# A change to a kernel

A Trainium2 kernel in Tile. Each change is traced through the code before it is run; then its result is given, and at the end why.

## The inputs

From the reference program:

~~~python
kernel_name = 'mk_gnn_preln_d1_gnn_r8_42dbf4'
_drawn_inputs = setup_inputs
def setup_inputs(seed: int=0):
    np.random.seed(seed)
    _w = jnp.asarray
    def _rec_inputs():
        import jax
        import jax.numpy as jnp
        _gk = jax.random.key(seed)
        x = -0.0003713 + 1 * jax.random.normal(jax.random.fold_in(_gk, 1), (12500, 128), jnp.float32)
        src = jax.random.randint(jax.random.fold_in(_gk, 2), (200000,), 0, 12500, jnp.int32)
        dst = jax.random.randint(jax.random.fold_in(_gk, 3), (200000,), 0, 12500, jnp.int32)
        _o = jnp.argsort(dst, stable=True)
        src = src[_o]
        dst = dst[_o]
        edge_weight = jax.random.uniform(jax.random.fold_in(_gk, 12), (200000,), jnp.float32, 0.0, 0.999999)
        return (x, src, dst, edge_weight)
    x, src, dst, edge_weight = _rec_inputs()
    def _L0_gnn_setup():
        import jax
        import jax.numpy as jnp
        import numpy as np
        N = 12500
        D = 128
        M = 200000
        TOPK = 16
        DECAY_LAMBDA = 1.0
        key = jax.random.key(seed)
        ks = jax.random.split(key, 7)
        scale = 1.0 / np.sqrt(D)
        return {'node_feats': jax.random.normal(ks[0], (N, D), jnp.float32), 'edge_index': jax.random.randint(ks[1], (2, M), 0, N, dtype=jnp.int64), 'edge_dt': jax.random.uniform(ks[2], (M,), jnp.float32), 'W_self': jax.random.normal(ks[3], (D, D), jnp.float32) * scale, 'W_msg': jax.random.normal(ks[4], (D, D), jnp.float32) * scale, 'W_Q': jax.random.normal(ks[5], (D, D), jnp.float32) * scale, 'W_K': jax.random.normal(ks[6], (D, D), jnp.float32) * scale}
    _L0_gnn_all = _L0_gnn_setup()
    _L0_gnn_in = {k: v for k, v in _L0_gnn_all.items() if k in ('W_self', 'W_msg', 'W_Q', 'W_K')}
    del _L0_gnn_all
    return {'x': x, 'src': src, 'dst': dst, 'edge_weight': edge_weight, 'L0_gnn_W_self': _L0_gnn_in['W_self'], 'L0_gnn_W_msg': _L0_gnn_in['W_msg'], 'L0_gnn_W_Q': _L0_gnn_in['W_Q'], 'L0_gnn_W_K': _L0_gnn_in['W_K']}
def setup_inputs(seed=0):
    import zlib
    import numpy as np
    out = dict(_drawn_inputs(seed))
    spreads = {}
    factors = {}
    for name, (base, spread) in spreads.items():
        noise = np.random.default_rng([zlib.crc32(name.encode()), seed]).standard_normal(out[name].shape)
        drawn = base * np.exp(spread * noise) if base else spread * noise
        out[name] = jnp.asarray(drawn.astype(out[name].dtype))
    for name, factor in factors.items():
        out[name] = (out[name] * factor).astype(out[name].dtype)
    return out
~~~

## The kernel

This version passes the check below. Parts that the changes do not touch are left out, as marked.

~~~python
import math
from contextlib import ExitStack
import concourse.bass as bass
import concourse.tile as tile
from concourse import mybir
from concourse.bass import ds
from concourse.masks import make_identity
from concourse._compat import with_exitstack
F32 = mybir.dt.float32
BF16 = mybir.dt.bfloat16
I32 = mybir.dt.int32
U32 = mybir.dt.uint32
U8 = mybir.dt.uint8
AF = mybir.ActivationFunctionType
# ... lines 15 to 20 stand in the diff
EPS = 1e-5
NEG = -(2.0 ** 120)
FLOOR = -(2.0 ** 119)
GC = 12
NQ = 4
QC = GC // NQ
QN = P // NQ
SQ = 32
HALO = 64
QE = QC * P
HW = QE + HALO
WB = -(-HW // P)
CPR = 14
GPR = 2
MID = QN // 2 - 1
# ... lines 36 to 44 stand in the diff
    return ap.unsqueeze(2).to_broadcast([ap.shape[0], ap.shape[1], n])
def upper(ap):
    return ap.bitcast(BF16).rearrange("p (n two) -> p n two", two=2)[:, :, 1]
@with_exitstack
def gnn_layer(
# ... lines 50 to 56 left out
    w_msg: bass.AP,
    w_q: bass.AP,
    w_k: bass.AP,
    out: bass.AP,
):
# ... lines 62 to 74 stand in the diff
    RR = -(-CH // CPR)
    RF = M // RW
    REM = M - RF * RW
    assert RR <= P and RF > 1 and (REM == 0 or REM >= P)
    CW = max(GC * (G + 1), RR * CPR)
    DW = GPR * GC * P
    DR = -(-G // GPR)
    DL = HALO + DW + P
    DF = M // DW
# ... lines 84 to 105 stand in the diff
    a_qk = const.tile([P, P], F32, name="a_qk")
    wselfT = const.tile([P, P], F32, name="wselfT")
# ... lines 108 to 115 stand in the diff
    own = [min(GC, CH - GC * g) for g in range(G)]
# ... lines 117 to 123 stand in the diff
                in_offset=bass.IndirectOffsetOnAxis(ap=index(j), axis=0))
        return d
    AT_ONCE = 32
# ... lines 127 to 129 left out
    def gathers_begun(n, behind=None):
        for _ in range(n):
            g, j = begun.pop(0)
            d = gather(g, j, j + 1, lambda j: idx_all[:, GC * g + j:GC * g + j + 1], x if g < RAW else h_tab)
            if behind is not None:
                tc.add_manual_dep(d.ins, behind.ins.name, SYNC, reason="behind a step of the beginning")
    def mm(*args, **how):
        pe["last"] = nc.tensor.matmul(*args, **how)
    def turn(*args):
        pe["last"] = nc.tensor.transpose(*args)
    def gather_behind(g, j):
        if j < own[g]:
            d = gather(g, j, j + 1, lambda j: idx_all[:, GC * g + j:GC * g + j + 1])
            tc.add_manual_dep(d.ins, pe["last"].ins.name, SYNC, reason="behind a product")
    def row_stats(pool, rows, n, name, between=lambda: None):
        st = pool.tile([rows.shape[0], n, 6], F32, bufs=1, name=f"st{name}")
        for t in range(n):
            if t == 3:
                between()
            nc.vector.bn_stats(st[:, t, :], rows[:, t, :])
        (m0, v0), (m1, v1) = ((st[:, :, k], st[:, :, k + 1]) for k in (1, 4))
        sm = pool.tile([rows.shape[0], n], F32, bufs=1, name=f"sm{name}")
        dm = pool.tile([rows.shape[0], n], F32, bufs=1, name=f"dm{name}")
        rs = pool.tile([rows.shape[0], n], F32, bufs=1, name=f"rs{name}")
        nc.vector.tensor_sub(dm, m0, m1)
        nc.vector.tensor_add(sm, m0, m1)
        nc.vector.scalar_tensor_tensor(dm, dm, D / 4.0, dm, op0=OP.mult, op1=OP.mult)
        nc.vector.tensor_add(rs, v0, v1)
        nc.vector.tensor_add(rs, rs, dm)
        nc.vector.tensor_scalar(rs, rs, 1.0 / D, EPS, op0=OP.mult, op1=OP.add)
        nc.scalar.sqrt(rs, rs)
        return rs, sm
    norms = []
    def normed(rows, n0, n1, rs, sm):
        if n0 == 0:
            nc.vector.reciprocal(rs, rs)
            nc.vector.scalar_tensor_tensor(sm, sm, -0.5, rs, op0=OP.mult, op1=OP.mult)
        for t in range(n0, n1):
            norms.append(nc.scalar.activation(rows[:, t, :], rows[:, t, :], AF.Relu, bias=sm[:, t:t + 1],
                                              scale=rs[:, t:t + 1]))
            n = len(norms)
            if 9 <= n <= HT and n % 3 == 0:
                gathers_begun(1, norms[-1])
    def raw_stats(g):
# ... lines 174 to 180 stand in the diff
    HP = largest_divisor(N, P)
    HT = N // HP
    sizes, left = [], HT
    for n in (5, 10, 20, 25, 25, 15):
        sizes.append(min(n, left))
        left -= sizes[-1]
    sizes = [n for n in sizes + [left] if n]
    cuts = [(a, b) for a, b in ((0, HP - HP % 16), (HP - HP % 16, HP)) if a < b]
    by_part = lambda a: a[0:N, :].rearrange("(p t) d -> p t d", t=HT)
    with tc.tile_pool(name="edges", bufs=1) as ep, ExitStack() as stage:
# ... lines 191 to 201 stand in the diff
            return [(p, q) for p, q in ((a, m), (m, b)) if p < q]
        def load_rows(t, a):
            for p0, p1 in sixteens(0, RF):
                nc.sync.dma_start(t[p0:p1, 0:RW], a[p0 * RW:p1 * RW].rearrange("(p c) -> p c", c=RW))
            if REM:
                nc.sync.dma_start(t[RF:RF + 1, 0:REM], a[RF * RW:M].rearrange("(p c) -> p c", p=1))
                nc.sync.dma_start(t[RF:RF + 1, REM:RW], a[0:RW - REM].rearrange("(p c) -> p c", p=1))
        def to_columns(rows, lo, put):
            for j0 in range(0, CPR, 4):
                j1 = min(j0 + 4, CPR)
                pt = bank("t", 2)
                for j in range(j0, j1):
                    nc.tensor.transpose(pt[:, (j - j0) * RR:(j - j0 + 1) * RR],
                                        rows[:, lo + j * P:lo + (j + 1) * P], ident[0:RR, 0:RR])
                put(lambda t: t[:, j0:j1, :],
                    pt[:, 0:(j1 - j0) * RR].rearrange("e (j p) -> e j p", p=RR))
        load_rows(src_r, src)
        nc.sync.dma_start(b_i[:, 1:UV], bass.AP(dst.tensor, dst.offset + QE - 1, [[QE, 1], [QE, UV - 1]]))
        make_identity(nc, ident)
        nc.gpsimd.iota(nvec, pattern=[[0, 1]], base=0, channel_multiplier=1,
# ... lines 222 to 227 stand in the diff
                nc.sync.dma_start(dst_r[p0:p1, :],
                                  bass.AP(dst.tensor, dst.offset + p0 * DW - HALO, [[DW, p1 - p0], [1, DL]]))
            nc.sync.dma_start(dst_r[DK:DK + 1, 0:HALO + M - DK * DW],
                              dst[DK * DW - HALO:M].rearrange("(p c) -> p c", p=1))
        xs, t = [], 0
        for i, n in enumerate(sizes):
            xg = prep.tile([HP, n, D], F32, name=f"xg{i}")
            for a, b in cuts:
# ... lines 236 to 258 stand in the diff
        nc.vector.tensor_copy(src_f[:, 4 * P:], src_r[:, 4 * P:RW])
# ... lines 260 to 272 stand in the diff
        dst_f = dst_r.bitcast(F32)
        near = m_r[:, :, 0, :]
        def lanes_made():
            for t in qh:
# ... lines 277 to 286 left out
            nc.vector.tensor_scalar(mid, nmod, -float(MID), None, op0=OP.add)
            of_part = form[:, 0:2 * NQ].rearrange("p (k c) -> p k c", c=2)
            nc.vector.tensor_scalar(of_part[:, :, 0], lane, mid, 2.0 * BIG, op0=OP.mult, op1=OP.mult)
            nc.vector.tensor_scalar(of_part[:, :, 1], lane, -BIG, None, op0=OP.mult)
# ... lines 291 to 303 stand in the diff
                c = HALO + QE * w
                nc.vector.tensor_scalar(near[:, w, :], dst_f[:, c:c + HW], dst_f[:, c - 1:c], float(MID + 1),
                                        op0=OP.subtract, op1=OP.subtract)
# ... lines 307 to 313 left out
        for i in range(len(xs)):
            if i + 1 < len(xs):
                stat[i + 1] = row_stats(prep, xs[i + 1][2], sizes[i + 1], f"x{i + 1}", lambda: between(i))
            else:
# ... lines 318 to 323 stand in the diff
        pw = bank("m", 2)
        nc.tensor.matmul(pw[:, 0:P], lhsT=ws[0], rhs=ws[1], start=True, stop=True)
        nc.tensor.transpose(pw[:, P:2 * P], ws[2], ident)
        nc.tensor.transpose(pw[:, 2 * P:3 * P], ws[3], ident)
        raw_normed(0)
        nc.scalar.mul(a_qk, pw[:, 0:P], 1.0 / math.sqrt(D))
        nc.scalar.copy(wselfT, pw[:, P:2 * P])
        nc.scalar.copy(wmsgT, pw[:, 2 * P:3 * P])
# ... lines 332 to 343 stand in the diff
                                       op0=OP.add, op1=OP.is_gt, accum_out=fell)
        spill = ep.tile([DR, NW], F32, name="spill")
        ends_at = lambda c: dst_f[:, c:c + DW - QE + 1:QE]
        c = HALO + QE
# ... lines 348 to 372 stand in the diff
        total = rows_pool.tile([1, 1], F32, name="total")
        nc.vector.tensor_reduce(total, pb[0:1, 0:4], axis=AX.X, op=OP.add)
        nc.vector.tensor_scalar(any_i, total, 1.0, None, op0=OP.min)
        nc.vector.tensor_scalar(uns, pb[0:1, 1:2], 1.0, None, op0=OP.min)
    later += [all_checked]
    def to_out(pool, po, hT_cols, agg, rden, x_t):
        agn = pool.tile([P, D], F32, name="agn")
        nc.scalar.activation(agn, agg, AF.Copy, scale=rden)
        nc.tensor.transpose(po[:, 0:P], agn, ident)
        aggT = pool.tile([P, P], F32, name="aggT")
# ... lines 383 to 388 left out
    def softmax_rest(pool, v16):
# ... lines 390 to 395 left out
        nc.scalar.activation(e16, v16, AF.Exp, bias=nm, accum_out=den)
        rden = pool.tile([P, 1], F32, name="rden")
        nc.vector.tensor_scalar(rden, den, 0.25, None, op0=OP.max)
# ... lines 399 to 440 stand in the diff
                    T[g]["hd"] = win.tile([P, GC, D], F32, name="hd", bufs=2)
# ... lines 442 to 452 stand in the diff
                a, b = SQ * (k // 4), SQ * (k % 4)
# ... lines 454 to 476 stand in the diff
            T[g]["v16"] = v16 = win.tile([P, TOPK], F32, name="v16")
            T[g]["nm"] = nm = win.tile([P, 1], F32, name="nm")
            nc.vector.max(v16[:, 0:8], ps)
            nc.vector.tensor_scalar(nm, v16[:, 0:1], CUT, -1.0, op0=OP.max, op1=OP.mult)
        def first_out(g):
            T[g]["rest"] = rest = win.tile([P, HW], F32, name="rest")
            nc.vector.match_replace(rest, T[g]["v16"][:, 0:8], T[g]["ps"][:, 0:HW], LOW)
        def second(g):
            nc.vector.max(T[g]["v16"][:, 8:16], T[g]["rest"])
        def second_out(g):
            nc.vector.match_replace(T[g]["rest"], T[g]["v16"][:, 8:16], T[g]["rest"], LOW)
        def exps(g):
            ps = T[g]["ps"][:, 0:HW]
            nc.scalar.activation(ps, ps, AF.Exp, bias=T[g]["nm"])
        def weights(g):
            T[g]["den"] = den = win.tile([P, 1], F32, name="den")
# ... lines 493 to 686 stand in the diff
    GP = largest_divisor(M // GR, P)
    GE = GR * GP
    NCHUNK = M // GE
    NB = NT + 1
    assert NCHUNK * GE == M and NB <= P
    with tc.tile_pool(name="gen", bufs=1) as gen, tc.If(nc.values_load(
            any_i[0:1, 0:1], min_val=0, max_val=1,
            skip_runtime_bounds_check_because="0 or 1") > 0):
        iot = gen.tile([P, TOPK + GE], F32, name="iot")
        nc.gpsimd.iota(iot, pattern=[[1, TOPK + GE]], base=0, channel_multiplier=0,
                       allow_small_or_imprecise_dtypes=True)
# ... lines 698 to 705 left out
        nc.gpsimd.iota(nid_g, pattern=[[P, NT]], base=0, channel_multiplier=1,
                       allow_small_or_imprecise_dtypes=True)
# ... lines 708 to 710 left out
        CP = largest_divisor(M, P)
# ... lines 712 to 716 left out
        count = gen.tile([CP, NB], F32, name="gcount")
# ... lines 718 to 720 left out
        pb = bank("m", 2)
        nc.tensor.matmul(pb[0:1, 0:NB], lhsT=ones[0:CP, :], rhs=count, start=True, stop=True)
        row = gen.tile([1, 4, NT + 1], F32, name="grow")
# ... lines 724 to 726 left out
        nc.vector.tensor_scalar(spread, uns, float(NCHUNK), 1.0, op0=OP.mult, op1=OP.add)
# ... lines 728 to 732 left out
        nc.vector.tensor_scalar(chi, chi, float(NCHUNK), None, op0=OP.min)
# ... lines 734 to 749 left out
        def chunk(k):
            k = nc.s_assert_within(k, 0, NCHUNK - 1,
                                   skip_runtime_bounds_check_because="the loop ends at NCHUNK or before")
# ... lines 753 to 762 left out
            hs = gen.tile([GP, GR, D], F32, name="ghs")
            nc.sync.dma_start(hs, h_edges[ds(k * GE, GE), :].rearrange("(c p) d -> p c d", p=GP))
            pt = bank("t", 2)
            for c in range(GR):
                nc.scalar.activation(hs[:, c, :], hs[:, c, :], AF.Copy, scale=dec[:, c:c + 1])
# ... lines 768 to 774 stand in the diff
            nc.vector.tensor_add(cand[:, TOPK:], ps[:, 0:GE], mask)
            nc.vector.tensor_copy(csrc[:, TOPK:], srcb)
# ... lines 777 to 791 left out
        def known(field, T, most, engines=None):
            more = {} if engines is None else {"engines": engines}
            return nc.values_load(rows_i[0:1, field, ds(T, 1)], min_val=0, max_val=most,
                                  skip_runtime_bounds_check_because="clamped above", **more)
        with tc.For_i(0, NT, 1) as T:
            n0 = known(0, T, N - P)
            nc.vector.tensor_copy(nid_t, nid_g[:, ds(T, 1)])
            h_r = gen.tile([P, D], F32, name="gh_r")
# ... lines 800 to 829 left out
def kernel(**inputs):
# ... lines 831 to 837 left out
    for name in _INS:
        a = _np.ascontiguousarray(inputs[name])
        arrays[f"in_{name}_dram"] = a
        args.append(nc.dram_tensor(f"in_{name}_dram", a.shape, _mybir.dt.from_np(a.dtype), kind="ExternalInput").ap())
    shape = arrays["in_x_dram"].shape
    args.append(nc.dram_tensor("out_0_dram", shape, F32, kind="ExternalOutput").ap())
# ... lines 844 to 847 left out
~~~

## The check

Each version is built for the chip and then run in the instruction-level simulator with its race detector on. The run must end, and the outputs must be finite and agree with the reference within bounds. A version can fail by a data race, a semaphore race, a deadlock, NaN or inf, wrong values, a read of memory that it has not written, or a refusal by the build. The simulator fills memory that was never written with NaN and refuses most reads of bytes that still belong to an earlier tile. Tile gives a tile its slot at its first write; tiles of one tag take their slots in the order in which the code first writes them, while other ready work may be reordered; a deadlock over slots is found when the kernel is built. The race detector takes semaphore waits and drains, with what follows from them, as order. Queue order serves between TensorE's matmuls and transposes, except in the row-tile case below; on another engine it does not order a compute instruction's write after an earlier compute instruction's read, whatever the distance. It also counts as data races, when nothing orders them, two engines on one PSUM bank and 32-partition quadrant, reads included; two matmuls from different row tiles of one tiling mode into one bank and quadrant; and two Pool instructions in which different Q7 cores both read or both write the same 16 partitions, the cores being counted from each operand's start partition. A wait on an engine's compute instruction covers its earlier compute instructions. Most reads of SBUF or PSUM bytes last written under another tensor's name are refused, padding included.

## Change 1, to the kernel above

~~~diff
--- before.py
+++ after.py
@@ -15,6 +15,7 @@
 OP = mybir.AluOpType
 AX = mybir.AxisListType
 SP = mybir.EngineType.SP
+ACT = mybir.EngineType.Activation
 PSUM = bass.MemoryType.PSUM
 P = 128
 TOPK = 16
@@ -36,9 +37,14 @@
 BIG = 2.0 ** 110
 CUT = -(2.0 ** 109)
 LOW = -(2.0 ** 126)
-TAIL = 3
-XT = 1024
 RAW = 5
+HB = 10
+SG = 2
+BN = 512
+BT = BN // P
+REACH = 64
+MQ = REACH + QN // 2
+MA = 2 * REACH + QN
 def largest_divisor(n, most):
     return max(d for d in range(1, most + 1) if n % d == 0)
 def bc(ap, n):
@@ -62,13 +68,15 @@
     nc = tc.nc
     N, D = x.shape
     (M,) = src.shape
-    assert D == P and N >= XT and M < 1 << 24
+    assert D == P and N >= BN and M < 1 << 24
     NT = -(-N // P)
     LAST = N - (NT - 1) * P
     CH = -(-M // P)
     G = -(-CH // GC)
-    assert G > TAIL + 2
-    U, TU = NQ * G, NQ * TAIL
+    U = NQ * G
+    NL = N * QE // M
+    assert NL * M == N * QE
+    NB = -(-N // BN)
     assert (CH - GC * (G - 1)) % QC == 0
     UV = -(-M // QE)
     RW = CPR * P
@@ -84,22 +92,22 @@
     DK = DF if M > DF * DW else DF - 1
     NW = GPR * NQ
     assert DR <= P and DK > 1 and DK * DW + P <= M and DK == DR - 1
+    RG = 4
+    assert DR * GPR % RG == 0
     const = ctx.enter_context(tc.tile_pool(name="const", bufs=1))
     dram = ctx.enter_context(tc.tile_pool(name="dram", bufs=1, space=bass.MemoryType.DRAM))
     psum = ctx.enter_context(tc.tile_pool(name="psum", bufs=1, space=PSUM))
-    h_tab = dram.tile([N + P, D], F32, name="h_tab")
-    x_end = dram.tile([XT + P, D], F32, name="x_end")
+    h_tab = dram.tile([N, D], F32, name="h_tab")
     m_rows = dram.tile([DR * GPR, NQ * 2 * HW], BF16, name="m_rows")
     h_edges = dram.tile([M, D], F32, name="h_edges")
     def bank(tag, bufs):
         return psum.tile([P, 512], F32, tag=tag, bufs=bufs, name=tag)
     ident = const.tile([P, P], F32, name="ident")
     ones = const.tile([P, 1], F32, name="ones")
-    quarters = const.tile([1, NQ, P], F32, name="quarters")
     nvec = const.tile([P, 1], F32, name="nvec")
     nmod = const.tile([P, 1], F32, name="nmod")
     apart = const.tile([2 * NQ + 1, P], BF16, name="apart")
-    rels = [const.tile([2 * NQ + 1, HW], BF16, name=f"rels{i}") for i in range(2)]
+    rels = [const.tile([2 * NQ + 1, RG * HW], BF16, name=f"rels{i}") for i in range(2)]
     qh = [const.tile([P, NQ * (P + QN)], F32, name=f"qh{i}") for i in range(3)]
     wt = [const.tile([P, WB * P], F32, name=f"wt{i}") for i in range(2)]
     wT = [const.tile([P, WB * P], F32, name=f"wT{i}") for i in range(2)]
@@ -108,8 +116,7 @@
     wmsgT = const.tile([P, P], F32, name="wmsgT")
     idx_all = const.tile([P, CW], I32, name="idx_all")
     dec_all = const.tile([P, CW], F32, name="dec_all")
-    idxo = const.tile([P, TAIL], I32, name="idxo")
-    row_i = const.tile([1, 2, U], I32, name="row_i")
+    row_i = const.tile([1, U], I32, name="row_i")
     any_i = const.tile([1, 1], I32, name="any_i")
     uns = const.tile([1, 1], F32, name="uns")
     rows_pool = ctx.enter_context(tc.tile_pool(name="rows", bufs=1))
@@ -117,7 +124,7 @@
     T = [{} for _ in range(G)]
     def gather(g, j0, j1, index, table=h_tab):
         if j0 == 0:
-            T[g]["hs"] = rows_pool.tile([P, GC, D], F32, name="hs", bufs=8)
+            T[g]["hs"] = rows_pool.tile([P, GC, D], F32, name="hs", bufs=HB)
         for j in range(j0, j1):
             d = nc.gpsimd.indirect_dma_start(
                 out=T[g]["hs"][:, j, :], out_offset=None, in_=table[0:N, :],
@@ -174,7 +181,21 @@
         T[g]["raw"] = row_stats(rows_pool, T[g]["hs"], own[g], f"r{g % 2}")
     def raw_normed(g):
         normed(T[g]["hs"], 0, own[g], *T[g]["raw"])
-    zpad = rows_pool.tile([P, D], F32, name="zpad")
+    B = [{} for _ in range(NB)]
+    tiles_of = lambda b: -(-(min(N, BN * (b + 1)) - BN * b) // P)
+    def block_loaded(into, table, b):
+        n = min(N, BN * (b + 1)) - BN * b
+        full = n // P
+        if full:
+            nc.sync.dma_start(into[:, 0:full, :],
+                              table[BN * b:BN * b + P * full, :].rearrange("(t p) d -> p t d", p=P))
+        if n > P * full:
+            nc.sync.dma_start(into[0:n - P * full, full, :], table[BN * b + P * full:BN * b + n, :])
+    def load_h(b, table=h_tab):
+        B[b]["hb"] = hb = rows_pool.tile([P, BT, D], F32, name="hb", bufs=2)
+        if BN * (b + 1) > N:
+            nc.vector.memset(hb, 0.0)
+        block_loaded(hb, table, b)
     later = []
     order = ctx.enter_context(ExitStack())
     order.enter_context(tc.manual_schedule())
@@ -191,11 +212,12 @@
         prep = stage.enter_context(tc.tile_pool(name="prep", bufs=1))
         src_r = ep.tile([RR, RW], I32, name="src_r")
         dst_r = ep.tile([DR, DL], I32, name="dst_r")
-        ew_r = ep.tile([RR, RW], F32, name="ew_r")
+        ew_r = src_r.bitcast(F32)
         m_r = ep.tile([DR, NW, 2, HW], BF16, name="m_r")
         b_i = ep.tile([1, U], I32, name="b_i")
         bad = ep.tile([P, 4], F32, name="bad")
-        row = ep.tile([1, 4, U + 1], F32, name="row")
+        row = ep.tile([1, 2, U + 1], F32, name="row")
+        line = ep.tile([1, UV], F32, name="line")
         ws = [ep.tile([P, P], F32, name=f"w{k}_sb") for k in range(4)]
         def sixteens(a, b):
             m = b - (b - a) % 16
@@ -222,6 +244,8 @@
                        allow_small_or_imprecise_dtypes=True)
         nc.gpsimd.iota(dst_r, pattern=[[1, DL]], base=1 << 21, channel_multiplier=0)
         nc.gpsimd.memset(dst_r[0:1, 0:HALO], -1)
+        nc.gpsimd.iota(line, pattern=[[NL, UV]], base=0, channel_multiplier=0,
+                       allow_small_or_imprecise_dtypes=True)
         def load_dst():
             nc.sync.dma_start(dst_r[0:1, HALO:DL], dst[0:DW + P].rearrange("(p c) -> p c", p=1))
             for p0, p1 in sixteens(1, DK):
@@ -236,23 +260,18 @@
                 nc.sync.dma_start(xg[a:b], by_part(x)[a:b, t:t + n, :])
             xs.append((t, n, xg))
             t += n
+            if i == 2:
+                load_h(0, x)
             if i == 3:
                 load_dst()
-            if i == 4:
-                load_rows(ew_r, ew)
         for t, w in zip(ws, (w_q, w_k, w_self, w_msg)):
             nc.sync.dma_start(t, w)
         nc.vector.memset(ones, 1.0)
-        nc.vector.memset(quarters, 0.0)
-        for k in range(NQ):
-            nc.vector.memset(quarters[:, k, QN * k:QN * (k + 1)], 1.0)
         for t in rels:
             nc.vector.memset(t, 1.0)
-        nc.vector.memset(zpad, 0.0)
         nc.vector.memset(bad, 0.0)
         nc.vector.memset(row, 0.0)
         nc.vector.memset(row[:, 0, UV:U + 1], float(N))
-        nc.vector.memset(row_i[:, 1, :], 0)
         nc.vector.memset(dec_all[:, RR * CPR:CW], 0.0)
         src_f = src_r.bitcast(F32)[:, 0:RW]
         nc.vector.tensor_copy(src_f[:, 0:4 * P], src_r[:, 0:4 * P])
@@ -260,13 +279,14 @@
         by_chunk = lambda t: t[:, 0:RR * CPR].rearrange("e (p j) -> e j p", j=CPR)
         to_columns(src_f, 0, lambda at, p: nc.vector.tensor_copy(at(by_chunk(idx_all)), p))
         gathers_begun(12)
+        load_rows(ew_r, ew)
         stat = {0: row_stats(prep, xs[0][2], sizes[0], "x0")}
         def finish(i):
             t0, n, xg = xs[i]
             normed(xg, 0, n, *stat[i])
             for a, b in cuts:
                 nc.sync.dma_start(by_part(h_tab)[a:b, t0:t0 + n, :], xg[a:b])
-        first, used, count = row[:, 0, 0:U], row[:, 1, 0:U], row[:, 2, 0:U]
+        first, count = row[:, 0, 0:U], row[:, 1, 0:U]
         side = ep.tile([P, NQ + 1], F32, name="side")
         lane = ep.tile([P, NQ], F32, name="lane")
         form = ep.tile([P, 2 * NQ + 1], F32, name="form")
@@ -291,13 +311,9 @@
             nc.vector.scalar_tensor_tensor(form[:, 2 * NQ:2 * NQ + 1], mid, -BIG, mid, op0=OP.mult, op1=OP.mult)
         def firsts_made():
             nc.vector.tensor_scalar(row[:, 0, 1:UV], b_i[:, 1:UV], 1.0, None, op0=OP.add)
-            nc.vector.tensor_copy(used, first)
             nc.vector.tensor_sub(count, row[:, 0, 1:U + 1], first)
-            nc.vector.tensor_scalar(row[:, 1, 0:U - TU], row[:, 0, 0:U - TU], float(N - QN), None, op0=OP.min)
-            nc.vector.tensor_copy(row_i[:, 0, :], used)
-            nc.vector.tensor_scalar(row[:, 3, 0:TU], row[:, 0, U - TU:U], float(-(N - XT)), 0.0,
-                                    op0=OP.add, op1=OP.max)
-            nc.vector.tensor_copy(row_i[:, 1, U - TU:U], row[:, 3, 0:TU])
+            nc.vector.tensor_copy(row_i, first)
+            nc.vector.tensor_sub(line, row[:, 0, 0:UV], line)
         def nears_begun():
             nc.vector.tensor_copy(dst_f, dst_r)
             for w in range(NW):
@@ -318,6 +334,7 @@
                 raw_stats(0)
                 finish(i)
         gathers_begun(len(begun), norms[-1])
+        block0 = row_stats(rows_pool, B[0]["hb"], BT, "b0")
         raw_stats(1)
         nc.scalar.activation(m_r[:, :, 1, :], near, AF.Square)
         nc.sync.dma_start(m_rows.rearrange("(r g) c -> r (g c)", g=GPR), m_r.rearrange("r w k c -> r (w k c)"))
@@ -332,12 +349,11 @@
         pb = bank("m", 2)
         nc.tensor.transpose(pb[0:2 * NQ + 1, 0:P], form, ident)
         nc.scalar.copy(apart, pb[0:2 * NQ + 1, 0:P])
-        for k, of in enumerate((used, count)):
-            ends = of[:, U - TU:U].rearrange("o (t h) -> o h t", h=NQ)
-            for h in range(NQ):
-                nc.tensor.matmul(pb[:, P + TAIL * k:P + TAIL * (k + 1)], lhsT=quarters[:, h, :], rhs=ends[:, h, :],
-                                 start=(h == 0), stop=(h == NQ - 1))
+        normed(B[0]["hb"], 0, BT, *block0)
         raw_normed(1)
+        decays = []
+        to_columns(ew_r, 0, lambda at, p: decays.append(
+            nc.scalar.activation(at(by_chunk(dec_all)), p, AF.Exp, scale=-1.0)))
         fell = ep.tile([DR, 1], F32, name="fell")
         drops = src_r.bitcast(BF16)[0:DR, 0:DW]
         nc.vector.scalar_tensor_tensor(drops, dst_f[:, HALO - 1:HALO - 1 + DW], 0.0, dst_f[:, HALO:HALO + DW],
@@ -348,25 +364,15 @@
         nc.vector.tensor_tensor(spill, ends_at(c - 1), ends_at(c + HALO), op=OP.is_equal)
         nc.vector.tensor_reduce(bad[0:DR, 2:3], spill, axis=AX.X, op=OP.add)
         nc.vector.tensor_copy(bad[0:DR, 1:2], fell)
-        bb = rows_pool.tile([P, 2, TAIL], F32, name="bb")
-        nc.vector.tensor_copy(bb, pb[:, P:P + 2 * TAIL].rearrange("p (a g) -> p a g", a=2))
-        decays = []
-        to_columns(ew_r, 0, lambda at, p: decays.append(
-            nc.scalar.activation(at(by_chunk(dec_all)), p, AF.Exp, scale=-1.0)))
         flags = ep.tile([1, 4], F32, name="flags")
         nc.vector.tensor_reduce(flags[:, 0:1], count, axis=AX.X, op=OP.max)
         nc.vector.tensor_scalar(flags[:, 0:1], flags[:, 0:1], float(QN - 1), None, op0=OP.is_gt)
-        nc.vector.tensor_scalar(flags[:, 1:2], row[:, 0, U - TU:U - TU + 1], float(N - XT), None, op0=OP.is_lt)
-        nc.vector.tensor_scalar(flags[:, 2:3], row[:, 0, U - TU - 1:U - TU], float(N - QN), None, op0=OP.is_gt)
-        nc.vector.tensor_reduce(bad[0:1, 3:4], flags[:, 0:3], axis=AX.X, op=OP.add)
+        nc.vector.tensor_tensor(line, line, line, op=OP.mult)
+        nc.vector.tensor_reduce(flags[:, 1:2], line, axis=AX.X, op=OP.max)
+        nc.vector.tensor_scalar(flags[:, 1:2], flags[:, 1:2], (REACH + 0.5) ** 2, None, op0=OP.is_gt)
+        nc.vector.tensor_reduce(bad[0:1, 3:4], flags[:, 0:2], axis=AX.X, op=OP.add)
         badc = rows_pool.tile([P, 4], F32, name="badc")
         nc.vector.tensor_copy(badc, bad)
-        t0 = ep.tile([P, TAIL], F32, name="t0")
-        t1 = ep.tile([P, TAIL], F32, name="t1")
-        nc.vector.tensor_scalar(t0, bb[:, 1, :], nmod, float(1 << 20), op0=OP.is_le, op1=OP.mult)
-        nc.vector.tensor_scalar(t1, bb[:, 0, :], nmod, None, op0=OP.add)
-        nc.vector.tensor_add(t1, t1, t0)
-        nc.vector.tensor_copy(idxo, t1)
     def all_checked():
         pb = bank("t", 2)
         nc.tensor.matmul(pb[0:1, 0:4], lhsT=ones, rhs=badc, start=True, stop=True)
@@ -399,42 +405,55 @@
         nc.vector.reciprocal(rden, rden)
         return top, e16, rden
     with tc.tile_pool(name="win", bufs=2) as win:
-        po = bank("o", 1)
-        def starts(g, row, n, most):
+        starts = {}
+        def starts_known(g):
+            n = min(SG, G - g)
+            valid = min(NQ * n, UV - NQ * g)
             _, found = nc.values_load_multi_w_load_instructions(
-                row_i[0:1, row, NQ * g:NQ * (g + n)], engines=[SP], min_val=0, max_val=most,
-                skip_runtime_bounds_check_because="clamped above")
+                row_i[0:1, NQ * g:NQ * g + valid], engines=[ACT], min_val=0, max_val=N,
+                skip_runtime_bounds_check_because="nodes' numbers")
             for k, st in enumerate(found):
-                T[g + k // NQ]["start", row, k % NQ] = st
-        def load_nodes(g):
-            k = G - TAIL
-            if g < k and g % 2 == 0:
-                starts(g, 0, min(2, k - g), N - QN)
-            if g >= k and (g - k) % 2 == 0:
-                starts(g, 0, min(2, G - g), N)
-            T[g]["h_r"] = rows_pool.tile([P, D], F32, name="h_r", bufs=3)
-            for h in range(NQ):
-                nc.sync.dma_start(T[g]["h_r"][QN * h:QN * (h + 1), :], h_tab[ds(T[g]["start", 0, h], QN), :])
-        def load_x(g):
-            k = G - TAIL
-            if g >= k and (g - k) % 2 == 0:
-                starts(g, 1, min(2, G - g), XT)
-            T[g]["x_t"] = rows_pool.tile([P, D], F32, name="x_t", bufs=6)
-            for h in range(NQ):
-                rows = x[ds(T[g]["start", 0, h], QN), :] if g < k else x_end[ds(T[g]["start", 1, h], QN), :]
-                nc.sync.dma_start(T[g]["x_t"][QN * h:QN * (h + 1), :], rows)
+                starts[NQ * g + k] = st
+        def at_window(u, base, cols):
+            st = nc.s_assert_within(starts[u] - base, 0, cols - QN, skip_runtime_bounds_check_because="told by line")
+            return ds(st, QN)
+        windows = lambda g: own[g] // QC
+        def h_turned(b):
+            B[b]["ph"] = po = bank("o", 2)
+            for t in range(tiles_of(b)):
+                turn(po[:, t * P:(t + 1) * P], B[b]["hb"][:, t, :], ident)
+        def h_out(b):
+            n = tiles_of(b) * P
+            B[b]["hT"] = win.tile([P, BN], F32, name="hT", bufs=4)
+            nc.scalar.copy(B[b]["hT"][:, 0:n], B[b]["ph"][:, 0:n])
+        def q_made(b):
+            n = tiles_of(b) * P
+            B[b]["pq"] = po = bank("o", 2)
+            mm(po[:, 0:n], lhsT=a_qk, rhs=B[b]["hT"][:, 0:n], start=True, stop=True)
+        def q_window(b):
+            if "q" not in B[b]:
+                B[b]["q"] = win.tile([P, MQ + BN + MQ], F32, name="qw", bufs=4)
+            return B[b]["q"]
+        def q_out(b):
+            n = tiles_of(b) * P
+            po = B[b]["pq"]
+            nc.scalar.copy(q_window(b)[:, MQ:MQ + n], po[:, 0:n])
+            if b:
+                nc.scalar.copy(q_window(b - 1)[:, MQ + BN:], po[:, 0:MQ])
+            if b + 1 < NB:
+                nc.scalar.copy(q_window(b + 1)[:, 0:MQ], po[:, BN - MQ:BN])
+        def placed(g):
+            if g % SG == 0:
+                starts_known(g)
+            for h in range(windows(g)):
+                u = NQ * g + h
+                b = (NL * u + QN // 2) // BN
+                nc.scalar.copy(qh[g % 3][:, (P + QN) * h:(P + QN) * h + QN],
+                               B[b]["q"][:, at_window(u, BN * b - MQ, MQ + BN + MQ)])
         def load_rels(g):
-            nc.sync.dma_start(rels[g % 2][0:2 * NQ, :], m_rows[g, :].rearrange("(k c) -> k c", k=2 * NQ))
-        def h_turned(g):
-            turn(po[:, 0:P], T[g]["h_r"], ident)
-        def h_out(g):
-            T[g]["hT"] = win.tile([P, P], F32, name="hT", bufs=7)
-            nc.scalar.copy(T[g]["hT"], po[:, 0:P])
-        def q_made(g):
-            mm(po[:, P:2 * P], lhsT=a_qk, rhs=T[g]["hT"], start=True, stop=True)
-        def q_out(g):
-            nc.scalar.copy(qh[g % 3].rearrange("d (h n) -> d h n", h=NQ)[:, :, 0:QN],
-                           po[:, P:2 * P].rearrange("d (h n) -> d h n", h=NQ))
+            if g % RG == 0:
+                nc.sync.dma_start(rels[g // RG % 2][0:2 * NQ, :].rearrange("k (g c) -> k g c", g=RG),
+                                  m_rows[g:g + RG, :].rearrange("g (k c) -> k g c", k=2 * NQ))
         def scaled(g, *js):
             for j in js:
                 if j == 0:
@@ -442,11 +461,13 @@
                 if j < own[g]:
                     nc.scalar.activation(T[g]["hd"][:, j, :], T[g]["hs"][:, j, :], AF.Copy,
                                          scale=dec_all[:, GC * g + j:GC * g + j + 1])
+        def turned_begun(g):
+            T[g]["hdT"] = win.tile([P, GC * P + HALO], F32, name="hdT", bufs=3)
+            if g == G - 1:
+                nc.vector.memset(T[g]["hdT"][:, own[g] * P:own[g] * P + HALO], 0.0)
         def edges_turned(g, *ks):
             if 0 in ks:
-                T[g]["hdT"] = win.tile([P, GC * P + HALO], F32, name="hdT", bufs=2)
-                if g == G - 1:
-                    nc.vector.memset(T[g]["hdT"][:, own[g] * P:own[g] * P + HALO], 0.0)
+                turned_begun(g)
             n = own[g]
             into = T[g]["hdT"][:, 0:n * P].rearrange("p (c e) -> p c e", e=P)
             for k in ks:
@@ -454,23 +475,21 @@
                 nc.vector.transpose(into[b:b + SQ, :, a:a + SQ], T[g]["hd"][a:a + SQ, 0:n, b:b + SQ])
         def edges_by_turns(g, c):
             if c == 0:
-                T[g]["hdT"] = win.tile([P, GC * P + HALO], F32, name="hdT", bufs=2)
-                if g == G - 1:
-                    nc.vector.memset(T[g]["hdT"][:, own[g] * P:own[g] * P + HALO], 0.0)
+                turned_begun(g)
             n = min(4, own[g] - c)
             pt = bank("t", 2)
             for k in range(n):
                 turn(pt[:, k * P:(k + 1) * P], T[g]["hd"][:, c + k, :], ident)
-            nc.vector.tensor_copy(T[g]["hdT"][:, c * P:(c + n) * P], pt[:, 0:n * P])
+            (nc.scalar.copy if c == 4 else nc.vector.tensor_copy)(T[g]["hdT"][:, c * P:(c + n) * P], pt[:, 0:n * P])
         def edges_over(g):
-            nc.scalar.copy(T[g - 1]["hdT"][:, GC * P:], T[g]["hdT"][:, 0:HALO])
-        windows = lambda g: own[g] // QC
-        def nodes_apart(g):
+            if g:
+                nc.scalar.copy(T[g - 1]["hdT"][:, GC * P:], T[g]["hdT"][:, 0:HALO])
+        def scores(g):
             T[g]["ps"] = ps = bank("s", 2)
-            mm(ps[:, 0:HW], lhsT=apart, rhs=rels[g % 2], start=True, stop=False)
-        def scores(g, h):
-            if h < windows(g):
-                mm(T[g]["ps"][:, 0:HW], lhsT=qh[g % 3][:, P * h:P * (h + 1)],
+            r = rels[g // RG % 2][:, HW * (g % RG):HW * (g % RG + 1)]
+            mm(ps[:, 0:HW], lhsT=apart, rhs=r, start=True, stop=False)
+            for h in range(windows(g)):
+                mm(ps[:, 0:HW], lhsT=qh[g % 3][:, P * h:P * (h + 1)],
                    rhs=T[g]["hdT"][:, QE * h:QE * h + HW], start=False, stop=(h == windows(g) - 1))
         def best_begun(g):
             ps = T[g]["ps"][:, 0:HW]
@@ -493,194 +512,234 @@
             nc.vector.scalar_tensor_tensor(wt[g % 2][:, 0:HW], T[g]["rest"], LOW, T[g]["ps"][:, 0:HW],
                                            op0=OP.is_equal, op1=OP.mult, accum_out=den)
         def one_over_sum(g):
-            T[g]["rden"] = rden = win.tile([P, 1], F32, name="rden", bufs=4)
+            T[g]["rden"] = rden = win.tile([P, 1], F32, name="rden")
             nc.vector.tensor_scalar(rden, T[g]["den"], 0.25, None, op0=OP.max)
             nc.vector.reciprocal(rden, rden)
+        def shares(g):
+            T[g]["diag"] = win.tile([P, P], F32, name="diag")
+            nc.scalar.activation(T[g]["diag"], ident, AF.Copy, scale=T[g]["rden"])
         def weights_turned(g):
             T[g]["pw"] = pw = bank("t", 2)
             for k in range(WB):
-                turn(pw[:, k * P:(k + 1) * P], wt[g % 2][:, k * P:(k + 1) * P], ident)
+                mm(pw[:, k * P:(k + 1) * P], lhsT=wt[g % 2][:, k * P:(k + 1) * P], rhs=T[g]["diag"],
+                   start=True, stop=True)
         def weights_out(g):
             nc.scalar.copy(wT[g % 2], T[g]["pw"])
-        def sums(g, *ks):
-            n = windows(g)
-            rows = T[g]["hs"].rearrange("p (h c) d -> p h c d", c=QC)
-            for k in ks:
-                if k == 0:
-                    T[g]["pa"] = bank("m", 2)
-                into = T[g]["pa"].rearrange("p (h d) -> p h d", d=P)
-                w = wT[g % 2][:, k * P:(k + 1) * P]
-                if k < QC:
-                    mm(into[:, 0:n, :], lhsT=w, rhs=rows[:, 0:n, k, :], start=(k == 0), stop=(k == QC - 1 and n < NQ))
-                elif n == NQ:
-                    mm(into[:, 0:n - 1, :], lhsT=w[0:HALO, :], rhs=rows[0:HALO, 1:n, 0, :], start=False, stop=False)
-                    mm(into[:, n - 1, :], lhsT=w[0:HALO, :], rhs=T[g + 1]["hs"][0:HALO, 0, :], start=False, stop=True)
+        def sums(g):
+            T[g]["pa"] = pa = bank("m", 2)
+            for h in range(windows(g)):
+                over = QC * (h + 1) < own[g] or g + 1 < G
+                for k in range(QC + over):
+                    j, n = QC * h + k, P if k < QC else HALO
+                    rows = T[g]["hs"][0:n, j, :] if j < own[g] else T[g + 1]["hs"][0:n, 0, :]
+                    mm(pa[:, QN * h:QN * (h + 1)], lhsT=rows, rhs=wT[g % 2][0:n, k * P + QN * h:k * P + QN * (h + 1)],
+                       start=(k == 0), stop=(k == QC + over - 1))
         def sums_out(g):
-            pa = T[g]["pa"]
-            T[g]["agn"] = agn = win.tile([P, D], F32, name="agn")
             for h in range(windows(g)):
-                r = slice(QN * h, QN * (h + 1))
-                nc.scalar.activation(agn[r, :], pa[r, h * P:(h + 1) * P], AF.Copy, scale=T[g]["rden"][r, :])
-            for h in range(windows(g), NQ):
-                nc.vector.memset(agn[QN * h:QN * (h + 1), :], 0.0)
-        def agg_turned(g):
-            turn(po[:, 3 * P:4 * P], T[g]["agn"], ident)
-        def agg_out(g):
-            T[g]["aggT"] = win.tile([P, P], F32, name="aggT")
-            nc.scalar.copy(T[g]["aggT"], po[:, 3 * P:4 * P])
-        def products(g):
-            mm(po[:, 2 * P:3 * P], lhsT=T[g]["hT"], rhs=wselfT, start=True, stop=False)
-            mm(po[:, 2 * P:3 * P], lhsT=T[g]["aggT"], rhs=wmsgT, start=False, stop=True)
-        def output(g):
-            T[g]["o"] = o = win.tile([P, D], F32, name="o", bufs=4)
-            nc.vector.scalar_tensor_tensor(o, po[:, 2 * P:3 * P], 0.0, T[g]["x_t"], op0=OP.max, op1=OP.add)
-        def store(g, h):
-            if g < G - TAIL:
-                nc.sync.dma_start(out[ds(T[g]["start", 0, h], QN), :], T[g]["o"][QN * h:QN * (h + 1), :])
-            elif h == NQ - 1:
-                k = g - (G - TAIL)
-                nc.gpsimd.indirect_dma_start(
-                    out=out[:, :], out_offset=bass.IndirectOffsetOnAxis(ap=idxo[:, k:k + 1], axis=0),
-                    in_=T[g]["o"], in_offset=None, bounds_check=N - 1, oob_is_err=False)
+                u = NQ * g + h
+                for b in range(NB):
+                    if BN * b - REACH - QN < NL * u < BN * (b + 1) + REACH:
+                        if "sum" not in B[b]:
+                            B[b]["sum"] = win.tile([P, MA + BN + MA], F32, name="sum", bufs=3)
+                            if b == NB - 1:
+                                nc.vector.memset(B[b]["sum"], 0.0)
+                        nc.scalar.copy(B[b]["sum"][:, at_window(u, BN * b - MA, MA + BN + MA)],
+                                       T[g]["pa"][:, QN * h:QN * (h + 1)])
+        def load_x(b):
+            B[b]["x"] = xb = win.tile([P, BT, D], F32, name="xb")
+            if BN * (b + 1) > N:
+                nc.vector.memset(xb, 0.0)
+            block_loaded(xb, x, b)
+        def products(b):
+            B[b]["po"] = po = bank("o", 2)
+            for t in range(tiles_of(b)):
+                c = slice(t * P, (t + 1) * P)
+                mm(po[:, c], lhsT=B[b]["hT"][:, c], rhs=wselfT, start=True, stop=False)
+                mm(po[:, c], lhsT=B[b]["sum"][:, MA + t * P:MA + (t + 1) * P], rhs=wmsgT, start=False, stop=True)
+        def output(b):
+            n = tiles_of(b)
+            B[b]["o"] = o = win.tile([P, BT, D], F32, name="o")
+            nc.vector.scalar_tensor_tensor(o[:, 0:n, :], B[b]["po"][:, 0:n * P].rearrange("p (t d) -> p t d", d=D), 0.0,
+                                           B[b]["x"][:, 0:n, :], op0=OP.max, op1=OP.add)
+        def store(b):
+            o = B[b]["o"]
+            n = min(N, BN * (b + 1)) - BN * b
+            full = n // P
+            if full:
+                nc.sync.dma_start(out[BN * b:BN * b + P * full, :].rearrange("(t p) d -> p t d", p=P), o[:, 0:full, :])
+            if n > P * full:
+                nc.sync.dma_start(out[BN * b + P * full:BN * b + n, :], o[0:n - P * full, full, :])
         def at(g, stage, *args):
             if 0 <= g < G:
                 stage(g, *args)
-        for i in range(-3, G - 3):
-            at(i + 3, load_nodes)
-            at(i + 1, load_rels)
-            at(i, load_x)
-            if i == 8:
-                nc.sync.dma_start(h_tab[N:N + P, :], zpad)
-                nc.sync.dma_start(x_end[XT:XT + P, :], zpad)
-                nc.sync.dma_start(x_end[0:XT, :], x[N - XT:N, :])
-            def more(*js):
-                if i >= 0 and i + RAW + 1 < G:
-                    for j in js:
-                        gather_behind(i + RAW + 1, j)
-            def edges(p, *ks):
-                more(2 * p)
+        need_q = [-(-(BN * b - REACH - QN + 1 - NL * (NQ - 1)) // (NL * NQ)) for b in range(NB)]
+        full_at = [min(G, -(-(BN * (b + 1) + REACH) // (NL * NQ))) - 1 for b in range(NB)]
+        def blocks(stage, when, i):
+            for b in range(NB):
+                if when[b] == i:
+                    stage(b)
+        load_rels(0)
+        h_turned(0)
+        h_out(0)
+        q_made(0)
+        q_out(0)
+        LAST_I = G - 7
+        for i in range(-2, LAST_I + 1):
+            if i + 2 >= RG:
+                at(i + 2, load_rels)
+            blocks(load_h, [None] + need_q[1:], i + 4)
+            blocks(load_x, full_at, i - 5)
+            blocks(store, full_at, i - 8)
+            def more(a, b):
+                if i + HB // 2 > RAW:
+                    for j in range(a, min(b, own[i + HB // 2])):
+                        gather_behind(i + HB // 2, j)
+            def edges(*ks):
                 at(i + 1, edges_turned, *ks)
-                at(i + 2, scaled, 2 * p, 2 * p + 1)
-            at(i, nodes_apart)
-            at(i - 1, second)
-            at(i - 1, exps)
-            edges(0, 0, 1, 2)
-            at(i, scores, 0)
-            more(1)
-            at(i - 2, sums_out)
-            at(i - 3, store, 3)
-            at(i - 1, second_out)
-            edges(1, 3, 4, 5)
-            at(i, scores, 1)
-            at(i - 2, agg_turned)
-            more(3)
-            at(i - 2, agg_out)
-            at(i - 1, weights)
-            edges(2, 6, 7, 8)
-            at(i - 1, one_over_sum)
+            blocks(q_out, [None] + need_q[1:], i + 1)
+            blocks(h_out, [None] + need_q[1:], i + 2)
+            at(i + 2, scaled, 0, 1)
+            at(i - 2, best_begun)
+            at(i - 1, scores)
+            more(0, 4)
+            edges(0, 1)
+            at(i - 2, first_out)
+            edges(2, 3)
+            at(i - 2, exps)
+            at(i - 2, second)
+            at(i - 3, weights_turned)
+            more(4, 8)
+            edges(4, 5)
+            at(i + 2, scaled, 2, 3, 4)
+            at(i - 2, second_out)
+            edges(6, 7)
+            at(i + 2, scaled, 5, 6)
             if i + 1 > 0:
                 at(i + 1, edges_over)
-            at(i, scores, 2)
-            at(i - 2, products)
-            more(5)
-            at(i - 1, weights_turned)
-            edges(3, 9, 10)
-            at(i - 1, weights_out)
-            at(i, scores, 3)
-            more(7)
-            at(i - 2, output)
-            at(i - 2, store, 0)
-            at(i, best_begun)
-            edges(4, 11, 12, 13)
-            at(i + 2, h_turned)
-            at(i - 1, sums, 0)
-            more(9)
-            at(i - 1, sums, 1)
-            at(i + 2, h_out)
-            at(i - 2, store, 1)
-            at(i, first_out)
-            edges(5, 14, 15)
-            at(i + 2, q_made)
-            at(i - 1, sums, 2)
-            more(11)
-            at(i - 1, sums, 3)
-            at(i + 2, q_out)
-            at(i - 2, store, 2)
+            at(i - 5, sums_out)
+            at(i - 2, weights)
+            at(i - 4, sums)
+            more(8, 12)
+            edges(8, 9)
+            at(i - 2, one_over_sum)
+            at(i + 2, scaled, 7, 8)
+            edges(10, 11)
+            at(i - 2, shares)
+            at(i, placed)
+            edges(12, 13)
+            at(i + 2, scaled, 9, 10, 11)
+            edges(14, 15)
+            at(i - 3, weights_out)
+            blocks(h_turned, [None] + need_q[1:], i + 3)
+            blocks(q_made, [None] + need_q[1:], i + 2)
+            blocks(products, full_at, i - 6)
+            blocks(output, full_at, i - 7)
             if i in range(-1, RAW - 3):
                 raw_stats(i + 3)
                 raw_normed(i + 3)
             if i > 0 and later:
                 later.pop(0)()
-        a, b, c, d = range(G - 4, G)
-        def searched(g):
-            best_begun(g)
-            first_out(g)
-            exps(g)
-        def weighed(g):
-            second(g)
-            second_out(g)
-            weights(g)
-            one_over_sum(g)
-        def summed(g):
-            weights_turned(g)
-            weights_out(g)
-            sums(g, *range(WB))
-        def put_out(g):
-            agg_turned(g)
-            agg_out(g)
-            products(g)
-            output(g)
-            for h in range(NQ):
-                store(g, h)
-        load_rels(c)
-        for g in (b, c, d):
-            load_x(g)
-        store(a - 2, NQ - 1)
-        exps(a)
-        sums_out(a - 1)
-        nodes_apart(b)
-        for h in range(NQ - 1):
-            scores(b, h)
-        load_rels(d)
-        edges_by_turns(c, 0)
-        weighed(a)
-        edges_over(c)
-        edges_by_turns(c, 4)
-        scores(b, NQ - 1)
-        put_out(a - 1)
-        edges_by_turns(c, 8)
-        searched(b)
-        summed(a)
-        h_turned(d)
-        h_out(d)
-        nodes_apart(c)
-        for h in range(NQ - 1):
-            scores(c, h)
-        q_made(d)
-        q_out(d)
-        scaled(d, *range(own[d]))
-        edges_by_turns(d, 0)
-        edges_over(d)
-        scores(c, NQ - 1)
-        weighed(b)
-        sums_out(a)
-        searched(c)
-        put_out(a)
-        summed(b)
-        nodes_apart(d)
-        for h in range(NQ):
-            scores(d, h)
-        weighed(c)
-        searched(d)
-        sums_out(b)
-        summed(c)
-        put_out(b)
-        weighed(d)
-        sums_out(c)
-        summed(d)
-        put_out(c)
-        sums_out(d)
-        put_out(d)
+        g = lambda k: G - k
+        gather(g(1), 0, own[g(1)], lambda j: idx_all[:, GC * g(1) + j:GC * g(1) + j + 1])
+        def searched(k):
+            best_begun(g(k))
+            first_out(g(k))
+            exps(g(k))
+            second(g(k))
+            second_out(g(k))
+            weights(g(k))
+            one_over_sum(g(k))
+            shares(g(k))
+        def summed(k):
+            weights_turned(g(k))
+            weights_out(g(k))
+            sums(g(k))
+        def written(k):
+            sums_out(g(k))
+            for b in range(NB):
+                if LAST_I - 5 < full_at[b] <= g(k) and "done" not in B[b]:
+                    B[b]["done"] = True
+                    if "x" not in B[b]:
+                        load_x(b)
+                    if "po" not in B[b]:
+                        products(b)
+                    if "o" not in B[b]:
+                        output(b)
+                    store(b)
+        def turned(k):
+            for c in range(0, own[g(k)], 4):
+                edges_by_turns(g(k), c)
+            edges_over(g(k))
+        for b in range(NB):
+            if LAST_I - 8 < full_at[b] <= LAST_I - 5:
+                if "x" not in B[b]:
+                    load_x(b)
+                if "po" not in B[b]:
+                    products(b)
+                if "o" not in B[b]:
+                    output(b)
+                store(b)
+                B[b]["done"] = True
+        load_x(NB - 1)
+        for b in range(1, NB):
+            if need_q[b] > LAST_I + 1:
+                for key, stage in (("hb", load_h), ("ph", h_turned), ("hT", h_out), ("pq", q_made)):
+                    if key not in B[b]:
+                        stage(b)
+                q_out(b)
+        for k in range(5, 0, -1):
+            load_rels(g(k))
+        scores(g(7))
+        searched(8)
+        written(11)
+        sums(g(10))
+        turned(5)
+        scaled(g(4), *range(GC))
+        placed(g(6))
+        scores(g(6))
+        summed(9)
+        written(10)
+        searched(7)
+        summed(8)
+        written(9)
+        turned(4)
+        scaled(g(3), *range(GC))
+        placed(g(5))
+        scores(g(5))
+        searched(6)
+        summed(7)
+        written(8)
+        searched(5)
+        summed(6)
+        written(7)
+        turned(3)
+        scaled(g(2), *range(GC))
+        placed(g(4))
+        scores(g(4))
+        summed(5)
+        written(6)
+        searched(4)
+        turned(2)
+        placed(g(3))
+        scores(g(3))
+        summed(4)
+        written(5)
+        searched(3)
+        placed(g(2))
+        placed(g(1))
+        scaled(g(1), *range(GC))
+        turned(1)
+        scores(g(2))
+        scores(g(1))
+        summed(3)
+        written(4)
+        searched(2)
+        written(3)
+        summed(2)
+        searched(1)
+        written(2)
+        summed(1)
+        written(1)
     assert not later
     order.close()
     GR = 4
@@ -768,7 +827,7 @@
                 nc.tensor.transpose(pt[:, c * GP:(c + 1) * GP], hs[:, c, :], ident[0:GP, 0:GP])
             hdT = gen.tile([P, GE], F32, name="ghdT")
             nc.scalar.copy(hdT, pt[:, 0:GE])
-            ps = bank("o", 1)
+            ps = bank("o", 2)
             nc.tensor.matmul(ps[:, 0:GE], lhsT=gT, rhs=hdT, start=True, stop=True)
             mask = gen.tile([P, GE], BF16, name="gmask")
             nc.vector.tensor_scalar(mask, dstb, nid_t, NEG, op0=OP.not_equal, op1=OP.mult)
~~~

### Trace

1. Hunks in order.
- Constants: `ACT`, `HB=10`, `SG=2`, `BN=512`, `BT=4`, `REACH=64`, `MQ=80`, `MA=160`, `RG=4`; `TAIL` and `XT` go.
- Sizes and tables: `NL`, `NB`; `h_tab` is N rows; `x_end`, `quarters`, `zpad`, `idxo` go; `rels` becomes [9,1792].
- Rows pool: `hs` has 10 slots, new `hb` 2.
- Preparation: `ew_r` aliases `src_r`; `line` tests the drift; `block0` is normalised from x; decays move up.
- Main loop: 512-node blocks with tags `hT`, `qw`, `sum`, `xb`, `o`; PSUM tag "o" gets 2 banks; registers move from SP to ACT; placement goes by dynamic free offset.
- Tail rewritten; the fallback asks for `bank("o", 2)`.

2. Numbers. CH=1563, G=131, own[130]=3, U=524, UV=521, NL=24 and 24·200000=12500·384, so that assert holds. NB=25, last block 212 nodes (2 tiles). DR=66, so 132 rows divide by RG=4. `N % HP`: HP=125, HT=100.

3. `ew_r = src_r.bitcast(F32)`. Does the load destroy source indices still needed? `load_rows(ew_r, ew)` follows the `to_columns(src_f...)` transposes and `idx_all` copies, so Tile makes it wait. `drops` also uses `src_r`'s bytes, but the decay `to_columns(ew_r...)` now precedes it in program order. The remainder row is filled by the last two DMAs in `load_rows`. Same tensor throughout.

4. `normed` on block 0 appends to `norms`. Could it pop an empty `begun`? The 100 x tiles already count to HT, and `9 <= n <= HT` blocks later pops.

5. Starts. `row_i` holds 524 values. `starts_known(130)` asks for min(4, 521-520)=1, and `windows(130)`=1. In the loop at most six groups stay live, 24 values; the old code kept about 32 on SP. All users, `placed` and `sums_out`, are ACT instructions. The registers for the subtractions cannot be counted from the print.

6. Query window: base 512b-80, 672 columns. b=(24u+16)//512 puts 24u in [512b-16, 512b+495]. With drift up to 64 the start offset runs 0 to 639, the end 671: inside. Who writes the margins? `q_out(b)` fills the right margin of b-1 and the left of b+1. need_q = 4, 9, 15, then +16 per three blocks; `q_out(b)` is at i=need-1, `placed(need)` one trip later. `need_q` solves 24(4g+3)+96 > 512b, exactly the first group that can reach block b. Block 24 fills columns to node 12544; window 520 starts near 12480 and ends near 12512. Written before read.

7. Drift: random sorted dst deviates at midpoint by about sqrt(50000)/16 = 14 nodes, so 64 is about 4.5 deviations; windows span about 24 nodes, limit 31. The fallback flag stays 0 on such data.

8. Sum window: base 512b-160, 832 columns. Included 24u runs 512b-95 to 512b+575; offset 1 to 799, end 831. Are all 512 centre columns written without a memset? The first included u has 24u ≤ 512b-72, start ≤ 512b-8; successive windows overlap because count ≤ 31; excluded later ones start at or past 512(b+1). Block 24 has the memset. Surplus columns of a window are overwritten by the next, on ACT in program order. `full_at` 5, 11, 16 (+16): `products` at +6 follows `sums_out` at +5.

9. Bank tag "o" with 2 slots: does it deadlock? ph is allocated at need-3 (1, 6, 12 mod 16), freed early next trip; pq at need-2 (2, 7, 13); po at full+6 (11, 1, 6), freed at the end of the next trip. Trip 12: old po and ph. Trip 1: ph, po. Trip 2: pq, old po. Trips 6 and 7 likewise. Never three. t+m+o+s = 8 banks, exactly PSUM's eight.

10. Other slots. `hs` of g is gathered at i=g-5; slot g-10 was last read by `sums(g-10)` at i=g-6. `more` starts with g=6 at i=1, as the old code did, and ends with 129; the tail gathers 130 into 120's slot, whose `sums(120)` ran at i=124. `hT(b+4)` comes at about 5.33b+18, after `products(b)` at about 5.33b+11. `rels` half for g is loaded at i=g-2, last read by `scores(g-5)` at i=g-4.

11. `sums`: lhsT rows [n,128], rhs 32 nodes, output 128×32. Each h starts a group with `start` after the previous h closed; `first_mm` clears bits, not data, so finished columns stay. For g=130 `over` is false; for g=129, h=3 it reads `T[130]["hs"][0:64,0,:]`. All K start at partition 0.

12. `diag` product: out[e,n]=wt[n,e]·rden[n]. A non-finite row of `wt` would now spread through 0·inf. For g=130 rows 32 to 127 belong to all-padding windows: dst differences 1, 2, 3 and on, near from -15 up to 16, so each row has a column at distance 0, with score 0, exp 1 and weight 1; den is at least 1. Finite on the printed lines; the omitted score lines are shared with the passing version.

13. Tail. `scores(124)` has its halo from `edges_over(125)` at i=124. 125 follows `turned(5)`, 126 `turned(4)`, 127 `turned(3)`, 128 `turned(2)`, 129 and 130 `turned(1)`. Tag s holds at most two. Tag m: `summed(9)` while 121 is live, then `written(10)`: two. Blocks: 21 is stored by the first loop (full 117), 22, 23, 24 by `written`. `q_out(24)` is completed before `placed(125)`. `load_x(24)` precedes 22 and 23 in tag `xb` of two slots: 24 keeps one, 22 and 23 pass through the other. Slots come from a free pool, so nothing cycles.

14. Space. Constants about 40 KB, rows about 67 KB, edges about 45 KB, prep about 55 KB: about 207,000 of about 212,800 bytes. Against the passing version the growth is +12288+4096+5376+2084 less 1536+3072+512+7168+2048+4200+2096, about 3.2 KB. The main phase is about 180 KB.

15. Names: `NB = NT + 1` rebinds after all block closures ran; `g = lambda` is not captured by earlier stages, which take g as parameter. `h_tab` reads at `N - P` stay in range.

16. Weighing: no certain fault. The riskiest access is the dynamic ACT write and read of `sum` and `qw`, closed by `BN * b - REACH - QN < NL * u < BN * (b + 1) + REACH` and the `need_q` timing. Residual risk: ACT registers and the out-of-order `xb`. The forecast is that it passes.

Verdict before the run: it passes the check (chance of passing: 77 in 100).

### Result

The version passed the check.

## Why change 1 passed

A near version read memory that it had not written, or went out of bounds:

~~~text
RuntimeError: Attempt to read data for sbuf tensor sum_18498 (id: 1415) accessed memory that's potentially conflicting with
  - sum_16748 (line 543, id: 1279)
~~~

From that version to this one:

~~~diff
--- before.py
+++ after.py
@@ -542,4 +542,6 @@
                         if "sum" not in B[b]:
                             B[b]["sum"] = win.tile([P, MA + BN + MA], F32, name="sum", bufs=3)
+                            if b == NB - 1:
+                                nc.vector.memset(B[b]["sum"], 0.0)
                         nc.scalar.copy(B[b]["sum"][:, at_window(u, BN * b - MA, MA + BN + MA)],
                                        T[g]["pa"][:, QN * h:QN * (h + 1)])
~~~

The easiest place to break was the short last block. Block 24 starts at node 12288 and holds 212 nodes, so `tiles_of(24)` is 2 and `products` reads `sum` columns 160 to 415, nodes 12288 to 12543. The last window, u=520, starts near node 12480 and covers 32 nodes, to about 12511. No window follows, so about the last 32 columns get no sum.

`if b == NB - 1: nc.vector.memset(B[b]["sum"], 0.0)` writes all 832 columns first, and Tile orders the window copies after it. The near version lacks only these lines. Its message names a read of `sum_18498` that meets bytes of `sum_16748`. The tag has three slots, so this is likely block 24 over block 21's tile. The deciding rule, from the check and the message, is that most reads of bytes last written under an earlier tile's name are refused, this one among them.

The inner blocks need no memset: with drift within 64 and counts within 31 their windows overlap and cross both edges. On a chip, the stale columns would feed only output rows that `store` skips, since it writes `o[0:84, 1, :]` of the last tile; not run.

The trace in hindsight. The forecast was right. Step 8 decided it and names the memset, but shows no unwritten column. The range is in step 6, for queries: filled "to node 12544", last window ending "near 12512". Step 16 rests on the inclusion condition and `need_q`, which leave block 24's end uncovered.

Step 8, "the first included u has 24u ≤ 512b-72", is false for b=0: the first u is 0, at 24u=0, and its window starts exactly at column 160.

Step 10, "starts with g=6 at i=1, as the old code did", is false on the trip: the old code gathered g=6 at i=0.

Step 12 leaned on left-out score lines. Steps 5 and 14 left the registers and the space total rough; the pass settles that both fit, and that the `xb` order does not deadlock.

To carry over. When overlapping dynamic windows fill a block that is then read in whole 128-column tiles, compare the last window's end with the last tile's end, and look for a write that covers the difference.
